# Block-diagonal weights for the first two mix units, built in output-slot storage, with a reworked PE warm-up and weight-load order

A Trainium2 kernel in raw Bass, reviewed for correctness before it was run.

## The reference

~~~python
import numpy as np
import jax
import jax.numpy as jnp
def _softmax(x, axis=-1):
    return jax.nn.softmax(x, axis=axis)
def _gelu(x):
    return jax.nn.gelu(x, approximate=True)
def _silu(x):
    return jax.nn.silu(x)
def _sigmoid(x):
    return jax.nn.sigmoid(x)
def _layernorm(x, axis=-1, eps=1e-05):
    m = jnp.mean(x, axis=axis, keepdims=True)
    v = jnp.var(x, axis=axis, keepdims=True)
    return (x - m) / jnp.sqrt(v + eps)
def _scatter_add(tgt, idx, src, axis=0):
    return tgt.at[idx].add(src)
def _segment_sum(src, seg, n):
    return jax.ops.segment_sum(src, seg, n)
kernel_name = 'mk_rec_standalone_d1_rec_r8_c248be'
def setup_inputs(seed: int=0):
    np.random.seed(seed)
    _w = jnp.asarray
    def _rec_inputs():
        import jax
        import jax.numpy as jnp
        _rk = jax.random.key(seed)
        r_feature = -0.0002422 + 0.999987 * jax.random.normal(jax.random.fold_in(_rk, 1), (512, 200, 64), jnp.float32)
        return r_feature
    r_feature = _rec_inputs()
    def _L0_rec_setup():
        import jax, jax.numpy as jnp
        import numpy as np
        B, F, E = (256, 200, 64)
        key = jax.random.key(seed)
        k1, k2 = jax.random.split(key)
        feature = jax.random.normal(k1, (B, F, E), dtype=jnp.float32)
        weight = 0.01 * jax.random.normal(k2, (F, E, E), dtype=jnp.float32)
        return {'feature': feature, 'weight': weight}
    _L0_rec_all = _L0_rec_setup()
    _L0_rec_in = {k: v for k, v in _L0_rec_all.items() if k in ('weight',)}
    del _L0_rec_all
    return {'r_feature': r_feature, 'L0_rec_weight': _L0_rec_in['weight']}
def reference(r_feature, L0_rec_weight):
    import jax
    import jax.numpy as jnp
    def _L0_rec_ref(feature, weight):
        import jax, jax.numpy as jnp
        import numpy as np
        B, F, E = (256, 200, 64)
        bilinear = jnp.einsum('bie,ied->bid', feature, weight)
        out = jnp.einsum('bid,bjd->bij', bilinear, feature)
        return out
    y = _L0_rec_ref(r_feature, L0_rec_weight)
    return y
_drawn_inputs = setup_inputs
def setup_inputs(seed=0):
    import zlib
    import numpy as np
    out = dict(_drawn_inputs(seed))
    spreads = {}
    factors = {}
    for name, (base, spread) in spreads.items():
        noise = np.random.default_rng([zlib.crc32(name.encode()), seed]).standard_normal(out[name].shape)
        drawn = base * np.exp(spread * noise) if base else spread * noise
        out[name] = jnp.asarray(drawn.astype(out[name].dtype))
    for name, factor in factors.items():
        out[name] = (out[name] * factor).astype(out[name].dtype)
    return out
~~~

## The kernel before

This version passed the check below.

~~~python
import concourse.bass as bass
from concourse import mybir
F32 = mybir.dt.float32
BATCH, FIELDS, EMB = 512, 200, 64
GROUPS = 4
HALVES = 2
QUADS = BATCH // GROUPS // 4
HALF_SAMPLES = 2 * QUADS
CHUNK, CHUNKS = 64, 3
TAIL, TAIL_FIRST, TAIL_TILE = 8, 192, 32
PART = FIELDS // 2
PIECES = 4
PIECE_QUADS = QUADS // PIECES
X_STRIPS = 2
X_LOADS = PIECES * X_STRIPS
PART1_AFTER = (1, 2, 3, 4, 5, 6, 7, 7)
BANK = 512
BANK_PAIRS = 4
BANK_FIELDS = BANK // HALF_SAMPLES
MIX_FIELDS = 2 * BANK_FIELDS
MIX_UNITS = CHUNK // MIX_FIELDS
TILES = QUADS // 4
MIX_AFTER = (1, 3, 5, 6)
TAIL_MIX_AFTER = 6
LAST_WAITED = MIX_AFTER[(PART - CHUNK) // MIX_FIELDS]
TAIL_CHUNK = [1] * (GROUPS - 1) + [CHUNKS - 1]
TAIL_AFTER = [(2, 4)] * (GROUPS - 1) + [(5, 7)]
SLOTS = 6
WARM_UPS = 8
STRIPS = 2
STRIP_STORES = STRIPS * 16
W_OWN = FIELDS // 2
OWN_FIELDS = MIX_FIELDS // 2
W_CUTS = [OWN_FIELDS * n for n in range(MIX_UNITS)] + [CHUNK // 2, CHUNK, W_OWN]
def own_index(field):
    unit, r = divmod(field, MIX_FIELDS)
    own = min(MIX_FIELDS, FIELDS - unit * MIX_FIELDS) // 2
    return r // own, unit * OWN_FIELDS + r % own
def half_rows(h):
    return slice(h * EMB, (h + 1) * EMB)
def next_chunk(g, c):
    return (g, c + 1) if c + 1 < CHUNKS else (g + 1, 0)
def walk(score, tail, mix, tail_mix):
    n = 0
    for m in range(MIX_UNITS):
        mix(n, 0, 0, m)
        n += 1
    for g in range(GROUPS):
        for c in range(CHUNKS):
            for t in range(TILES):
                for u in range(2):
                    score(n, g, c, t, u)
                    n += 1
                if c == TAIL_CHUNK[g] and t in TAIL_AFTER[g]:
                    tail(n, g, TAIL_AFTER[g].index(t))
                    n += 1
                to, chunk = next_chunk(g, c)
                if t in MIX_AFTER and to < GROUPS:
                    mix(n, to, chunk, MIX_AFTER.index(t))
                    n += 1
                if c == 0 and t == TAIL_MIX_AFTER:
                    tail_mix(n, g)
                    n += 1
def count_copies():
    copies, readers, number, tiles = [], [], {}, []
    def add(n, act, dve, banks, *key):
        a, d = copies[-1] if copies else (0, 0)
        copies.append((a + act, d + dve))
        readers.append(banks)
        number[key] = n
    def score(n, g, c, t, u):
        add(n, u == 0, u == 1, ((u,), (u,)), "score", g, c, t, u)
        if u == 1:
            tiles.append(("score", g, c, t))
    def tail(n, g, e):
        add(n, e == 0, e == 1, ((e,), (e,)), "tail", g, e)
        if e == 1:
            tiles.append(("tail", g))
    def mix(n, g, c, m):
        add(n, 1 if m % 2 == 0 else 2, 2 if m % 2 == 0 else 1, ((m % 2,), (1 - m % 2,)), "mix", g, c, m)
    def tail_mix(n, g):
        add(n, 1, 1, ((0, 1), ()), "tail_mix", g)
    walk(score, tail, mix, tail_mix)
    return copies, readers, number, tiles
COPIES, READERS, NUMBER, OUT_TILES = count_copies()
TILE_OF = {tile: k for k, tile in enumerate(OUT_TILES)}
def build(nc, x, weight, out, out_tail):
    sb = lambda name, shape: nc.alloc_sbuf_tensor(name, shape, F32)
    w_sb = sb("w_sb", [128, 2, W_OWN, EMB])
    x_sb = sb("x_sb", [128, 3, QUADS, PART, 2])
    mixed = sb("mixed", [128, 2, QUADS, CHUNK, 2])
    tails = sb("tails", [128, QUADS, 2 * TAIL_TILE // (2 * TAIL), HALVES, TAIL])
    tile = sb("tile", [128, SLOTS, 2, HALVES, 2 * FIELDS])
    psum = nc.alloc_psum_tensor("psum", [128, 2 * BANK_PAIRS, BANK], F32)
    sem = nc.alloc_semaphore
    zeroed = sem("zeroed")
    w_loaded = [sem(f"w_loaded{n}") for n in range(len(W_CUTS) - 1)]
    w_crossed = [sem("w_crossed_act"), sem("w_crossed_dve"), sem("w_crossed_pool")]
    part0_loaded = [sem(f"part0_loaded{b}") for b in range(2)]
    part1_loaded = [sem(f"part1_loaded{p}") for p in range(PIECES)]
    unit_ready = sem("unit_ready")
    copied = [sem("copied_act"), sem("copied_dve")]
    slot_out = [sem(f"slot_out{s}") for s in range(SLOTS)]
    def x_piece(n):
        p, i = divmod(n, X_STRIPS)
        return p, slice(i, None, X_STRIPS), slice(p * PIECE_QUADS, (p + 1) * PIECE_QUADS)
    def load_part0(eng, g, n):
        p, strip, quads = x_piece(n)
        eng.dma_start(x_sb[strip, 2 * (g % 2), quads], x[g, 0, strip, quads]).then_inc(part0_loaded[g % 2], 16)
    def load_part1(eng, g, n):
        p, strip, quads = x_piece(n)
        eng.dma_start(x_sb[strip, 1, quads], x[g, 1, strip, quads]).then_inc(part1_loaded[p], 16)
    with nc.Block() as block:
        @block.sync
        def _(sp):
            def load_w(n):
                own = slice(W_CUTS[n], W_CUTS[n + 1])
                sp.dma_start(w_sb[:, 0, own, :], weight[:, own, :]).then_inc(w_loaded[n], 16)
            load_w(0)
            for n in range(X_LOADS):
                load_part0(sp, 0, n)
            for n in range(1, MIX_UNITS):
                load_w(n)
            for n in range(X_LOADS):
                load_part1(sp, 0, n)
            for n in range(MIX_UNITS, len(W_CUTS) - 1):
                load_w(n)
            for k, (kind, g, *rest) in enumerate(OUT_TILES):
                to = out_tail[g] if kind == "tail" else out[g, rest[0], rest[1]]
                for e in range(2):
                    n = NUMBER[("tail", g, e) if kind == "tail" else ("score", g, *rest, e)]
                    sp.wait_ge(copied[e], COPIES[n][e])
                    if k == len(OUT_TILES) - 1:
                        sp.dma_start(to[:, e], tile[:, k % SLOTS, e]).then_inc(slot_out[k % SLOTS], 16)
                if k < len(OUT_TILES) - 1:
                    for i in range(STRIPS):
                        sp.dma_start(to[i::STRIPS], tile[i::STRIPS, k % SLOTS]).then_inc(slot_out[k % SLOTS], 16)
                if kind == "score" and g + 1 < GROUPS:
                    c, t = rest
                    if c == 0:
                        load_part0(sp, g + 1, t)
                    if c == CHUNKS - 1:
                        for n in range(X_LOADS):
                            if PART1_AFTER[n] == t:
                                load_part1(sp, g + 1, n)
            for s in range(SLOTS):
                sp.wait_ge(slot_out[s], STRIP_STORES * len(range(s, len(OUT_TILES), SLOTS)))
        @block.gpsimd
        def _(pool):
            nc.gpsimd.memset(tails[:], 0.0).then_inc(zeroed, 1)
            done = 0
            units = list(range(MIX_UNITS, CHUNKS * MIX_UNITS))
            for unit in units[:MIX_UNITS] + [CHUNKS * MIX_UNITS] + units[MIX_UNITS:]:
                own = slice(unit * OWN_FIELDS, min((unit + 1) * OWN_FIELDS, W_OWN))
                pool.wait_ge(w_loaded[MIX_UNITS if unit < 2 * MIX_UNITS else MIX_UNITS + 1], 16)
                for h in range(HALVES):
                    if done:
                        pool.wait_ge(w_crossed[2], done)
                    nc.gpsimd.tensor_copy(w_sb[half_rows(h), 1, own, :], w_sb[half_rows(1 - h), 0, own, :]).then_inc(
                        w_crossed[2], 1)
                    done += 1
        @block.tensor
        def _(pe):
            def wait_bank(n, b):
                old = n - BANK_PAIRS
                if old >= 0:
                    for e in READERS[old][b]:
                        if b == 0 or e not in READERS[old][0]:
                            pe.wait_ge(copied[e], COPIES[old][e])
            def wait_copies(n):
                for e in range(2):
                    pe.wait_ge(copied[e], COPIES[n][e])
            def wait_part0(g):
                pe.wait_ge(part0_loaded[g % 2], 16 * X_LOADS * (g // 2 + 1))
            def wait_part1(g, p):
                pe.wait_ge(part1_loaded[p], 16 * X_STRIPS * (g + 1))
            def w_field(h, field):
                own, place = own_index(field)
                return w_sb[half_rows(h), 0 if own == h else 1, place, :]
            def x_field(g, h, field):
                part = 1 if field >= PART else 2 * (g % 2)
                return x_sb[half_rows(h), part, :, field % PART, :]
            def x_sample(g, h, quad, pair):
                return x_sb[half_rows(h), g % 2:g % 2 + 2, quad, :, pair]
            def mix(n, g, c, m):
                first = c * CHUNK + m * MIX_FIELDS
                if c == 0 and m == 0:
                    wait_part0(g)
                if g == 0 and c == 0:
                    pe.wait_ge(w_loaded[m], 16)
                    for e in range(2):
                        pe.wait_ge(w_crossed[e], m + 1)
                elif g == 0:
                    pe.wait_ge(w_crossed[2], 2 * ((c - 1) * MIX_UNITS + m + 1 + (c > 1)))
                if first <= PART < first + MIX_FIELDS:
                    for p in range(4 * LAST_WAITED // PIECE_QUADS + 1, PIECES):
                        wait_part1(g, p)
                bank = n % BANK_PAIRS * 2
                for r in range(BANK_FIELDS):
                    for swap in range(2):
                        field = first + swap * BANK_FIELDS + r
                        if r == 0:
                            wait_bank(n, swap)
                        for h in range(HALVES):
                            last = nc.tensor.matmul(
                                psum[half_rows(h ^ swap), bank + swap, r * HALF_SAMPLES:(r + 1) * HALF_SAMPLES],
                                w_field(h, field), x_field(g, h, field), start=True, stop=True)
                last.then_inc(unit_ready, 1)
            def warm_up():
                pe.wait_ge(zeroed, 1)
                zeros = tails[:, 0:8].rearrange("p q b h r -> p (q b h r)")
                for _ in range(WARM_UPS):
                    nc.tensor.matmul(psum[:, 2 * BANK_PAIRS - 1, :], zeros[:, 0:128], zeros, start=True, stop=True)
            def tail_mix(n, g):
                wait_bank(n, 0)
                if g == 0:
                    pe.wait_ge(w_crossed[2], 2 * (MIX_UNITS + 1))
                for r in range(TAIL):
                    for h in range(HALVES):
                        last = nc.tensor.matmul(
                            psum[half_rows(h), n % BANK_PAIRS * 2, r * HALF_SAMPLES:(r + 1) * HALF_SAMPLES],
                            w_field(h, TAIL_FIRST + r), x_field(g, h, TAIL_FIRST + r),
                            start=True, stop=True)
                last.then_inc(unit_ready, 1)
            def score(n, g, c, t, u):
                if t == 0 and u == 0:
                    wait_copies(NUMBER["mix", g, c, MIX_UNITS - 1])
                if c == 0 and u == 0 and t <= LAST_WAITED and 4 * t % PIECE_QUADS == 0:
                    wait_part1(g, 4 * t // PIECE_QUADS)
                for a in range(2):
                    quad = 4 * t + 2 * u + a
                    for pair in range(2):
                        for h in range(HALVES):
                            if a == 0 and pair == 0:
                                wait_bank(n, h)
                            last = nc.tensor.matmul(
                                psum[half_rows(pair), n % BANK_PAIRS * 2 + h, a * FIELDS:(a + 1) * FIELDS],
                                mixed[half_rows(h), (CHUNKS * g + c) % 2, quad, :, pair],
                                x_sample(g, h, quad, pair), start=True, stop=True)
                last.then_inc(unit_ready, 1)
            def tail(n, g, e):
                if e == 0:
                    pe.wait_ge(zeroed, 1)
                    wait_copies(NUMBER["tail_mix", g])
                for half_unit in range(2):
                    wait_bank(n, half_unit)
                    for piece in range(2):
                        for pair in range(2):
                            for column in range(4):
                                quad = 16 * e + 8 * half_unit + 4 * piece + column
                                weights = tails[:, quad].rearrange("p b h r -> p (b h r)")
                                last = nc.tensor.matmul(
                                    psum[column * TAIL_TILE:(column + 1) * TAIL_TILE,
                                         n % BANK_PAIRS * 2 + half_unit, piece * FIELDS:(piece + 1) * FIELDS],
                                    weights[:, pair * TAIL_TILE:(pair + 1) * TAIL_TILE],
                                    x_sb[:, g % 2:g % 2 + 2, quad, :, pair], start=pair == 0, stop=pair == 1)
                last.then_inc(unit_ready, 1)
            warm_up()
            walk(score, tail, mix, tail_mix)
        def copies(eng, copy, engine):
            def copy_tile(n, k):
                if k >= SLOTS:
                    eng.wait_ge(slot_out[k % SLOTS], STRIP_STORES * (k // SLOTS))
                bank = n % BANK_PAIRS * 2
                copy(tile[:, k % SLOTS, engine], psum[:, bank:bank + 2, 0:2 * FIELDS]).then_inc(copied[engine], 1)
            def score(n, g, c, t, u):
                if u == engine:
                    eng.wait_ge(unit_ready, n + 1)
                    copy_tile(n, TILE_OF["score", g, c, t])
            def tail(n, g, e):
                if e == engine:
                    eng.wait_ge(unit_ready, n + 1)
                    copy_tile(n, TILE_OF["tail", g])
            def mix(n, g, c, m):
                eng.wait_ge(unit_ready, n + 1)
                swap = (m + engine) % 2
                source = psum[:, n % BANK_PAIRS * 2 + swap, :].rearrange(
                    "p (r q s) -> p q r s", r=BANK_FIELDS, q=QUADS)
                first = m * MIX_FIELDS + swap * BANK_FIELDS
                to = mixed[:, (CHUNKS * g + c) % 2, :, first:first + BANK_FIELDS, :]
                if swap:
                    for h in range(HALVES):
                        copy(to[half_rows(h)], source[half_rows(1 - h)]).then_inc(copied[engine], 1)
                else:
                    copy(to, source).then_inc(copied[engine], 1)
            def tail_mix(n, g):
                eng.wait_ge(unit_ready, n + 1)
                eng.wait_ge(zeroed, 1)
                source = psum[half_rows(engine), n % BANK_PAIRS * 2, :].rearrange(
                    "p (r q b) -> p q b r", r=TAIL, q=QUADS)
                copy(tails[half_rows(engine), :, 0:4:3, engine, :], source).then_inc(copied[engine], 1)
            for n in range(MIX_UNITS):
                own = slice(n * OWN_FIELDS, (n + 1) * OWN_FIELDS)
                eng.wait_ge(w_loaded[n], 16)
                copy(w_sb[half_rows(engine), 1, own, :], w_sb[half_rows(1 - engine), 0, own, :]).then_inc(
                    w_crossed[engine], 1)
            walk(score, tail, mix, tail_mix)
        @block.scalar
        def _(act):
            copies(act, nc.scalar.copy, 0)
        @block.vector
        def _(dve):
            copies(dve, nc.vector.tensor_copy, 1)
def kernel(r_feature, L0_rec_weight):
    import numpy as np
    import concourse.bacc as bacc
    from concourse.bass_utils import run_bass_kernel_spmd
    x = np.asarray(r_feature).reshape(GROUPS, HALVES, QUADS, 2, 2, PART, EMB)
    x = np.ascontiguousarray(x.transpose(0, 4, 1, 6, 2, 5, 3)).reshape(GROUPS, 2, HALVES * EMB, QUADS, PART, 2)
    w = np.empty((HALVES, EMB, W_OWN, EMB), np.float32)
    for field in range(FIELDS):
        own, place = own_index(field)
        w[own, :, place] = np.asarray(L0_rec_weight)[field]
    w = w.reshape(HALVES * EMB, W_OWN, EMB)
    nc = bacc.Bacc("TRN2", target_bir_lowering=False, num_devices=1)
    args = [nc.dram_tensor("x_dram", x.shape, F32, kind="ExternalInput").ap(),
            nc.dram_tensor("w_dram", w.shape, F32, kind="ExternalInput").ap()]
    shapes = {"out_dram": (GROUPS, CHUNKS, TILES, 128, 2, HALVES, 2 * FIELDS),
              "out_tail_dram": (GROUPS, 128, 2, HALVES, 2 * FIELDS)}
    args += [nc.dram_tensor(n, s, F32, kind="ExternalOutput").ap() for n, s in shapes.items()]
    build(nc, *args)
    r = run_bass_kernel_spmd(nc, [{"x_dram": x, "w_dram": w}], core_ids=[0]).results[0]
    rows = r["out_dram"].reshape(GROUPS, CHUNKS, TILES, 2, CHUNK, 2, HALVES, 2, FIELDS)
    rows = rows.transpose(0, 6, 2, 5, 7, 3, 1, 4, 8).reshape(GROUPS, HALVES, HALF_SAMPLES, TAIL_FIRST, FIELDS)
    tail = r["out_tail_dram"].reshape(GROUPS, 4, 2, HALVES, TAIL, 2, 2, 2, FIELDS)
    tail = tail.transpose(0, 3, 5, 6, 7, 1, 2, 4, 8).reshape(GROUPS, HALVES, HALF_SAMPLES, TAIL, FIELDS)
    whole = np.concatenate([rows, tail], axis=3)
    whole[1::2] = np.concatenate([whole[1::2, ..., PART:], whole[1::2, ..., :PART]], axis=-1)
    return whole.reshape(BATCH, FIELDS, FIELDS)
~~~

## The change

The first two mix units of group 0 now run as full 128x128 matmuls. Each field's 64x64 weight sits in both diagonal blocks of a zeroed 128x128 stationary, so one matmul serves both sample halves and each result bank needs one straight copy, with one bank per engine. The block-diagonal weights borrow output slots 3 to 5 of `tile`, which are not needed until the fourth output tile. The second weight slice is loaded ahead of the features, and the warm-up becomes ten long and sixty short matmuls into bank 0 so that the PE stays busy until the first data arrives.

~~~diff
--- before.py
+++ after.py
@@ -25,9 +25,11 @@
 LAST_WAITED = MIX_AFTER[(PART - CHUNK) // MIX_FIELDS]
 TAIL_CHUNK = [1] * (GROUPS - 1) + [CHUNKS - 1]
 TAIL_AFTER = [(2, 4)] * (GROUPS - 1) + [(5, 7)]
 SLOTS = 6
-WARM_UPS = 8
+LONG_WARM_UPS, SHORT_WARM_UPS = 10, 60
+DIAGONALS = 2
+DIAGONAL_SLOT = 3
 STRIPS = 2
 STRIP_STORES = STRIPS * 16
 W_OWN = FIELDS // 2
 OWN_FIELDS = MIX_FIELDS // 2
@@ -39,8 +41,10 @@
 def half_rows(h):
     return slice(h * EMB, (h + 1) * EMB)
 def next_chunk(g, c):
     return (g, c + 1) if c + 1 < CHUNKS else (g + 1, 0)
+def is_diagonal(g, c, m):
+    return g == 0 and c == 0 and m < DIAGONALS
 def walk(score, tail, mix, tail_mix):
     n = 0
     for m in range(MIX_UNITS):
         mix(n, 0, 0, m)
@@ -76,8 +80,11 @@
         add(n, e == 0, e == 1, ((e,), (e,)), "tail", g, e)
         if e == 1:
             tiles.append(("tail", g))
     def mix(n, g, c, m):
+        if is_diagonal(g, c, m):
+            add(n, 1, 1, ((0,), (1,)), "mix", g, c, m)
+            return
         add(n, 1 if m % 2 == 0 else 2, 2 if m % 2 == 0 else 1, ((m % 2,), (1 - m % 2,)), "mix", g, c, m)
     def tail_mix(n, g):
         add(n, 1, 1, ((0, 1), ()), "tail_mix", g)
     walk(score, tail, mix, tail_mix)
@@ -90,11 +97,15 @@
     x_sb = sb("x_sb", [128, 3, QUADS, PART, 2])
     mixed = sb("mixed", [128, 2, QUADS, CHUNK, 2])
     tails = sb("tails", [128, QUADS, 2 * TAIL_TILE // (2 * TAIL), HALVES, TAIL])
     tile = sb("tile", [128, SLOTS, 2, HALVES, 2 * FIELDS])
+    diagonal = tile[:, DIAGONAL_SLOT:SLOTS].rearrange("p s u h c -> p (s u h c)")
+    diagonal = diagonal[:, 0:DIAGONALS * MIX_FIELDS * 2 * EMB].rearrange("p (f c) -> p f c", c=2 * EMB)
     psum = nc.alloc_psum_tensor("psum", [128, 2 * BANK_PAIRS, BANK], F32)
     sem = nc.alloc_semaphore
     zeroed = sem("zeroed")
+    diagonal_zeroed = sem("diagonal_zeroed")
+    on_diagonal = [sem("on_diagonal_act"), sem("on_diagonal_dve")]
     w_loaded = [sem(f"w_loaded{n}") for n in range(len(W_CUTS) - 1)]
     w_crossed = [sem("w_crossed_act"), sem("w_crossed_dve"), sem("w_crossed_pool")]
     part0_loaded = [sem(f"part0_loaded{b}") for b in range(2)]
     part1_loaded = [sem(f"part1_loaded{p}") for p in range(PIECES)]
@@ -115,12 +126,13 @@
         def _(sp):
             def load_w(n):
                 own = slice(W_CUTS[n], W_CUTS[n + 1])
                 sp.dma_start(w_sb[:, 0, own, :], weight[:, own, :]).then_inc(w_loaded[n], 16)
-            load_w(0)
+            for n in range(DIAGONALS):
+                load_w(n)
             for n in range(X_LOADS):
                 load_part0(sp, 0, n)
-            for n in range(1, MIX_UNITS):
+            for n in range(DIAGONALS, MIX_UNITS):
                 load_w(n)
             for n in range(X_LOADS):
                 load_part1(sp, 0, n)
             for n in range(MIX_UNITS, len(W_CUTS) - 1):
@@ -147,8 +159,9 @@
                 sp.wait_ge(slot_out[s], STRIP_STORES * len(range(s, len(OUT_TILES), SLOTS)))
         @block.gpsimd
         def _(pool):
             nc.gpsimd.memset(tails[:], 0.0).then_inc(zeroed, 1)
+            nc.gpsimd.memset(diagonal, 0.0).then_inc(diagonal_zeroed, 1)
             done = 0
             units = list(range(MIX_UNITS, CHUNKS * MIX_UNITS))
             for unit in units[:MIX_UNITS] + [CHUNKS * MIX_UNITS] + units[MIX_UNITS:]:
                 own = slice(unit * OWN_FIELDS, min((unit + 1) * OWN_FIELDS, W_OWN))
@@ -185,8 +198,19 @@
             def mix(n, g, c, m):
                 first = c * CHUNK + m * MIX_FIELDS
                 if c == 0 and m == 0:
                     wait_part0(g)
+                if is_diagonal(g, c, m):
+                    for e in range(2):
+                        pe.wait_ge(on_diagonal[e], 2 * (m + 1))
+                    for bank in range(2):
+                        for r in range(BANK_FIELDS):
+                            field = first + bank * BANK_FIELDS + r
+                            last = nc.tensor.matmul(
+                                psum[:, n % BANK_PAIRS * 2 + bank, r * HALF_SAMPLES:(r + 1) * HALF_SAMPLES],
+                                diagonal[:, field, :], x_sb[:, 0, :, field, :], start=True, stop=True)
+                    last.then_inc(unit_ready, 1)
+                    return
                 if g == 0 and c == 0:
                     pe.wait_ge(w_loaded[m], 16)
                     for e in range(2):
                         pe.wait_ge(w_crossed[e], m + 1)
@@ -208,10 +232,13 @@
                 last.then_inc(unit_ready, 1)
             def warm_up():
                 pe.wait_ge(zeroed, 1)
                 zeros = tails[:, 0:8].rearrange("p q b h r -> p (q b h r)")
-                for _ in range(WARM_UPS):
-                    nc.tensor.matmul(psum[:, 2 * BANK_PAIRS - 1, :], zeros[:, 0:128], zeros, start=True, stop=True)
+                for _ in range(LONG_WARM_UPS):
+                    nc.tensor.matmul(psum[:, 0, :], zeros[:, 0:128], zeros, start=True, stop=True)
+                for k in range(SHORT_WARM_UPS):
+                    rows = zeros[half_rows(0), 0:EMB]
+                    nc.tensor.matmul(psum[half_rows(k % 2), 0, 0:EMB], rows, rows, start=True, stop=True)
             def tail_mix(n, g):
                 wait_bank(n, 0)
                 if g == 0:
                     pe.wait_ge(w_crossed[2], 2 * (MIX_UNITS + 1))
@@ -272,8 +299,14 @@
                     eng.wait_ge(unit_ready, n + 1)
                     copy_tile(n, TILE_OF["tail", g])
             def mix(n, g, c, m):
                 eng.wait_ge(unit_ready, n + 1)
+                if is_diagonal(g, c, m):
+                    first = m * MIX_FIELDS + engine * BANK_FIELDS
+                    source = psum[:, n % BANK_PAIRS * 2 + engine, :].rearrange(
+                        "p (r q s) -> p q r s", r=BANK_FIELDS, q=QUADS)
+                    copy(mixed[:, 0, :, first:first + BANK_FIELDS, :], source).then_inc(copied[engine], 1)
+                    return
                 swap = (m + engine) % 2
                 source = psum[:, n % BANK_PAIRS * 2 + swap, :].rearrange(
                     "p (r q s) -> p q r s", r=BANK_FIELDS, q=QUADS)
                 first = m * MIX_FIELDS + swap * BANK_FIELDS
@@ -291,8 +324,15 @@
                 copy(tails[half_rows(engine), :, 0:4:3, engine, :], source).then_inc(copied[engine], 1)
             for n in range(MIX_UNITS):
                 own = slice(n * OWN_FIELDS, (n + 1) * OWN_FIELDS)
                 eng.wait_ge(w_loaded[n], 16)
+                if n < DIAGONALS:
+                    block = slice(engine * EMB, (engine + 1) * EMB)
+                    eng.wait_ge(diagonal_zeroed, 1)
+                    for of in range(HALVES):
+                        fields = slice(n * MIX_FIELDS + of * OWN_FIELDS, n * MIX_FIELDS + (of + 1) * OWN_FIELDS)
+                        copy(diagonal[half_rows(engine), fields, block], w_sb[half_rows(of), 0, own, :]).then_inc(
+                            on_diagonal[engine], 1)
                 copy(w_sb[half_rows(engine), 1, own, :], w_sb[half_rows(1 - engine), 0, own, :]).then_inc(
                     w_crossed[engine], 1)
             walk(score, tail, mix, tail_mix)
         @block.scalar
~~~

## The check

The check is the build for the chip, then a run in the instruction-level simulator with its race detector on. The run must end, and the outputs must be finite and agree with the reference within bounds. The ways it can end:

A. it passes
B. a data race: two accesses to the same memory (SBUF, PSUM or DRAM) that nothing orders, a PSUM bank conflict among them
C. a semaphore race: a wait that different increments can meet, or an increment or clear that is not ordered with a wait and can change what the wait sees
D. deadlock or hang: instructions wait on each other for ever, whether the build finds the cycle, the simulator stops, or the run times out
E. NaN or inf turns up in an output or on the way
F. wrong values: finite, but they differ from the reference by more than the check allows
G. a read of memory that was never written or still holds another tile's data, or an access out of bounds
H. the build refuses the kernel: no space, an operand or instruction that the hardware rules do not allow, or a check of the builder such as low-precision accumulation
I. the chip stops the program with an error

## The review, before the run

**Diagonal buffer aliasing `tile` (highest risk).** Slots 3..5 hold 3·1600 = 4800 floats per partition, and the view takes 2·16·2·64 = 4096, so it fits.
- The writers are Pool (memset), ACT (partitions 0-63, columns 0-63) and DVE (partitions 64-127, columns 64-127). Both copying engines pass `eng.wait_ge(diagonal_zeroed, 1)` first.
- PE reads it in units 0 and 1 after `pe.wait_ge(on_diagonal[e], 2 * (m + 1))`. Each engine increments twice per n, giving 2 and then 4, which match the waits at m = 0 and 1. Each semaphore has a single in-order incrementer.
- The next writers are `copy_tile` for k = 3..5, which skip the `slot_out` wait because k < SLOTS. They first wait `unit_ready >= n + 1` with n at least 4. PE reaches that count only after the matmuls of units 0 and 1. PE had itself waited for both engines' diagonal copies, and through them for the memset.
- So the PE reads, and ACT-over-DVE, DVE-over-ACT and either over Pool, are all ordered. Both engines overwrite the whole slot before SP stores it.

**Dropped waits on `w_loaded[0]`, `w_loaded[1]`.** PE still reads native `w_sb` places 0..15 from group 1 on. The chain is DMA, ACT/DVE wait, diagonal copy, `on_diagonal`, PE. The old code already relied on such a chain: for c > 0, PE waits only `w_crossed[2]`, while Pool waits `w_loaded[4]` or `[5]`. The crossed copies of units 0 and 1 still run, and unit 2's wait `w_crossed[e] >= 3` covers them.

**Weight indices.** `own_index` puts r = 0..7 of unit n on half 0 and r = 8..15 on half 1, at places 8n..8n+7. The loop copies `w_sb[half_rows(of), 0, own, :]` to fields `n*16 + of*8` onward. Both sides are [64, 8, 64]. Result row h·64+d is the sum over e of w[e,d]·x[h,e], which is the old value. The off-diagonal blocks add exact zeros.

**Result layout.** The matmul puts field `first + bank*8 + r` in columns r·64..r·64+63 of its bank, ordered (quad, pair). Engine e reads bank e as (p, q, r, s) into `mixed[:, 0, :, m*16+e*8 : +8, :]`. The shapes agree at [128, 32, 8, 2], and all 512 columns are written. Fields 0..31 lie below PART, so `x_sb[:, 0, :, field, :]` is right, after `wait_part0(0)` reaches 128.

**Copy counts.** The diagonal units add (1,1) each, giving (1,1) and (2,2). Unit 2 gives (3,4) and unit 3 gives (5,5), matching the increments issued. READERS `((0,), (1,))` makes units 4 and 5 wait ACT for the first bank and DVE for the second. `is_diagonal` cannot hold later, since `next_chunk` never returns (0, 0).

**Warm-up in bank 0 (least trust).** Long ones write the full tile. Short ones use row tile 0 with output at partition 0 or 64, then unit 0 writes with the full array. Everything is PE in program order with `start=True`, and nothing reads the bank before `unit_ready` is 1. The Trainium skill's PSUM page says matmul writes land in issue order and that the PE-PE hazard is between different row tiles. Short warm-ups share one row tile and the full-array matmuls overlap it. The old kernel likewise wrote bank 7 full-tile and later with 64-row tiles, with no completion wait between. `zeros[half_rows(0), 0:EMB]` is [64, 64] and legal on both sides. `tails` is changed later only by copies that wait on `unit_ready`.

**Deadlock.** Pool runs both memsets before any wait. SP issues all initial loads without waiting. ACT and DVE need only those for their setup copies, and PE needs theirs besides the loads and Pool's work. There is no cycle.

**Build.** There is no new SBUF, and three extra semaphores bring the total to 28. The local name `block` inside `copies` does not touch the outer `block`, which decorates in `build`'s own scope. No reference to `WARM_UPS` remains.

**Numerics.** Everything stays fp32, and the added products are zeros times finite features.

Chances: A 93%, B 3%, C 0.5%, D 0.5%, E 0.5%, F 1%, G 0.5%, H 1%, I 0%.

Forecast: A

## The result

The version passed the check. It also gave the right result on a Trainium2 chip.

## An earlier try

An earlier version of this change failed with a data race:

~~~text
RaceCondition: Serialization hazard (Pool instruction with Q7 core 4 writing SBUF partitions 64-79 then Pool instruction with Q7 core 0 writing SBUF partitions 64-79): the earlier instruction is Pool instruction #5 and engine Pool is only synchronized with Pool instructions through #4 when the current instruction issues; two Q7 cores both reading, or both writing, the same 16 SBUF partitions at the same time can corrupt data and hang the Pool engine (seen on trn2 hardware). Make the Pool engine wait for the earlier instruction's completion before it issues the current one.
Earlier instruction:
I-530 :  PL Memset out=[dt.float32@tails_set:[[2048, 128], [1, 2048]]] mode=Const constant=0  update:S[zeroed]++1
Current instruction:
I-532 :  PL Memset out=[dt.float32@tile_set+619200:[[9600, 64], [128, 32], [1, 64]]] mode=Const constant=0  update:S[beside_zeroed]++1
~~~

From that version to this one:

~~~diff
--- before.py
+++ after.py
@@ -103,7 +103,7 @@
     psum = nc.alloc_psum_tensor("psum", [128, 2 * BANK_PAIRS, BANK], F32)
     sem = nc.alloc_semaphore
     zeroed = sem("zeroed")
-    beside_zeroed = sem("beside_zeroed")
+    diagonal_zeroed = sem("diagonal_zeroed")
     on_diagonal = [sem("on_diagonal_act"), sem("on_diagonal_dve")]
     w_loaded = [sem(f"w_loaded{n}") for n in range(len(W_CUTS) - 1)]
     w_crossed = [sem("w_crossed_act"), sem("w_crossed_dve"), sem("w_crossed_pool")]
@@ -160,9 +160,7 @@
         @block.gpsimd
         def _(pool):
             nc.gpsimd.memset(tails[:], 0.0).then_inc(zeroed, 1)
-            for h in range(HALVES):
-                beside = slice((1 - h) * EMB, (2 - h) * EMB)
-                nc.gpsimd.memset(diagonal[half_rows(h), :, beside], 0.0).then_inc(beside_zeroed, 1)
+            nc.gpsimd.memset(diagonal, 0.0).then_inc(diagonal_zeroed, 1)
             done = 0
             units = list(range(MIX_UNITS, CHUNKS * MIX_UNITS))
             for unit in units[:MIX_UNITS] + [CHUNKS * MIX_UNITS] + units[MIX_UNITS:]:
@@ -202,8 +200,6 @@
                 if c == 0 and m == 0:
                     wait_part0(g)
                 if is_diagonal(g, c, m):
-                    if m == 0:
-                        pe.wait_ge(beside_zeroed, HALVES)
                     for e in range(2):
                         pe.wait_ge(on_diagonal[e], 2 * (m + 1))
                     for bank in range(2):
@@ -237,13 +233,11 @@
             def warm_up():
                 pe.wait_ge(zeroed, 1)
                 zeros = tails[:, 0:8].rearrange("p q b h r -> p (q b h r)")
-                bank = 2 * BANK_PAIRS - 1
                 for _ in range(LONG_WARM_UPS):
-                    nc.tensor.matmul(psum[:, bank, :], zeros[:, 0:128], zeros, start=True, stop=True)
+                    nc.tensor.matmul(psum[:, 0, :], zeros[:, 0:128], zeros, start=True, stop=True)
                 for k in range(SHORT_WARM_UPS):
-                    h, to = k % 2, half_rows(k // 2 % 2)
-                    nc.tensor.matmul(psum[to, bank, 0:EMB], zeros[half_rows(h), 0:EMB], zeros[half_rows(h), 0:EMB],
-                                     start=True, stop=True)
+                    rows = zeros[half_rows(0), 0:EMB]
+                    nc.tensor.matmul(psum[half_rows(k % 2), 0, 0:EMB], rows, rows, start=True, stop=True)
             def tail_mix(n, g):
                 wait_bank(n, 0)
                 if g == 0:
@@ -333,6 +327,7 @@
                 eng.wait_ge(w_loaded[n], 16)
                 if n < DIAGONALS:
                     block = slice(engine * EMB, (engine + 1) * EMB)
+                    eng.wait_ge(diagonal_zeroed, 1)
                     for of in range(HALVES):
                         fields = slice(n * MIX_FIELDS + of * OWN_FIELDS, n * MIX_FIELDS + (of + 1) * OWN_FIELDS)
                         copy(diagonal[half_rows(engine), fields, block], w_sb[half_rows(of), 0, own, :]).then_inc(
~~~

## Which parts matter

Each of these was run through the same check:

- the change without its part at lines 276 to 295 (from `swap = (m + engine) % 2`) of the kernel before: deadlocked ("DeadlockException: Deadlock detected! / simulate(): machine quiescent with 29 timeline(s) still parked — deadlock: /   core 0 I-4391: parked on SemWait { wait: SyncWait { sync_type: semaphore, id: 119, ant_name: Some("unit_ready"), wait_mode: sem_ge_imm, wait_value: Some(1), wait_reg: None }, receive_overhead_ns: 8 }")

## Why

**Pool against Pool, which the earlier try decides.** The earlier version cleared the off-diagonal blocks with two 64-partition memsets after the `tails` memset. Its failing instruction is the one at `tile_set+619200`. With 9600 floats per partition that is partition 64, offset 4800, the start of slot 3, so it is the h = 1 memset.

The message says Q7 core 0 writes partitions 64-79 there, while core 4 may still be writing them for `tails`. The bytes differ; the clash is two cores on the same 16 partitions. The present line `nc.gpsimd.memset(diagonal, 0.0).then_inc(diagonal_zeroed, 1)` spans all 128 partitions, as `tails[:]` does. Each core therefore meets its own partitions again, and no wait between the two is needed.

The next Pool instruction is the h = 0 copy, which writes from partition 0 upward. The h = 1 copy, which writes from partition 64, comes after `pool.wait_ge(w_crossed[2], done)`. Taking h = 1 first would put a 64-based write behind the memset with no wait for the memset's completion, the shape that was refused (not run).

**The wider memset needs a new wait.** It now also covers the diagonal blocks, which ACT and DVE fill. `eng.wait_ge(diagonal_zeroed, 1)` orders the zeros before the weights. Without it Pool and the copying engines would write the same bytes unordered (not run). PE no longer waits for the memset directly, because `on_diagonal` carries that order.

**The fill and its consumer, which the run with a part left out bears on.** In code order PE reaches `pe.wait_ge(on_diagonal[e], 2 * (m + 1))` in unit 0 before the matmul that increments `unit_ready`. ACT and DVE finish the setup loop, then reach `eng.wait_ge(unit_ready, n + 1)` with n = 0.

With the fill and the diagonal copy-out removed, nothing increments `on_diagonal`. PE stays at its wait, and the copying engines wait for PE. The tool shows a wait for `unit_ready` at 1, which agrees. It is a missing producer, not a cycle. The two pieces were removed together, so the run does not test the copy-out alone.

In the passing version each engine increments twice per unit, so the waits for 2 and 4 are met.

**Storage shared with output slots.** The view needs 4096 floats of 4800. Slot 3 is first overwritten for tile 3. Counting `walk`: mixes are n = 0 to 3, tiles 0 and 1 take 4 to 7, a mix takes 8, tile 2 takes 9 and 10, and tile 3 takes 11 and 12. ACT waits for `unit_ready` at 12, long after units 0 and 1 have been read.

**Copy counts.** `add(n, 1, 1, ((0,), (1,)), "mix", g, c, m)` makes the totals after four mixes (5, 5). With the old counts they would be (6, 6), and the first score would wait for a sixth copy that follows only later work (not run). The reader entry matters less: that same `wait_copies` already covers all four mixes before any of their banks is reused.

**Not settled.** The earlier try also alternated row halves in its short warm-ups, into one bank. The run stopped on the Pool hazard, so it does not show whether those warm-ups were faulty. No run separates the move to bank 0 or the load order from the rest.

## On a chip

The version gave the right result on a Trainium2 chip, so correctness there rests on that run as well as on the simulator. Nothing shown says whether the longer warm-up or the new load order gains time. For the short warm-ups the comfort comes from the code, which keeps them on one row half, and from the Trainium skill's PSUM page, which names different row tiles in one bank and quadrant as the hazard.

## The review in hindsight

The forecast was right. The step that carried most was the chain for the borrowed slots: `diagonal_zeroed` before the fills, `on_diagonal` before PE, and `unit_ready` before `copy_tile` overwrites the slot.

There is one real gap. The review touches the two adjacent memsets as a pair only under deadlock: "Pool runs both memsets before any wait." It never asks whether two Pool instructions without a wait between them are safe across Q7 cores, and that is exactly where the earlier try failed. The closing argument was in the code: `tails[:]` and `diagonal` both start at partition 0 and span 128 partitions, and the later h = 1 copy waits on `w_crossed[2]`.

Least trust went to the warm-up, while the area with a demonstrated hazard went unexamined. The claim that the reader entries make units 4 and 5 wait is true but redundant, since `wait_copies` before the first score already covers those banks.

## What to carry to other kernels

When a change adds a GpSimd instruction beside another, compare the start partitions of all their operands, inputs included, as well as their bytes: the earlier try was refused for two memsets of different tensors because different Q7 cores wrote the same 16 partitions. If widening a memset removes the hazard, check who else writes the newly covered bytes and add the wait there. When a consumer moves to a new semaphore, confirm that its producer is issued, because the run without the fill, and without the copy-out removed along with it, deadlocked.
